# A change to a kernel

A Trainium2 kernel in Tile. Each change is traced through the code before it is run; then its result is given, and at the end why.

## The inputs

The reference program's inputs, by name, type and shape:

~~~text
L0_attn_x: float32 [4, 1024, 256]
L0_attn_wq: float32 [256, 256]
L0_attn_w_down: float32 [256, 128]
L0_attn_wk_up: float32 [128, 256]
L0_attn_wv_up: float32 [128, 256]
L0_attn_wo: float32 [256, 256]
L0_ffn_q_nw: float32 [255, 256]
L0_ffn_q_nb: float32 [255]
L0_ffn_q_w1: float32 [256, 256, 16]
L0_ffn_q_b1: float32 [256, 16]
L0_ffn_q_w2: float32 [256, 16, 256]
L0_ffn_q_b2: float32 [256, 256]
L0_ffn_k_nw: float32 [255, 256]
L0_ffn_k_nb: float32 [255]
L0_ffn_k_w1: float32 [256, 256, 16]
L0_ffn_k_b1: float32 [256, 16]
L0_ffn_k_w2: float32 [256, 16, 256]
L0_ffn_k_b2: float32 [256, 256]
L0_ffn_v_nw: float32 [255, 256]
L0_ffn_v_nb: float32 [255]
L0_ffn_v_w1: float32 [256, 256, 16]
L0_ffn_v_b1: float32 [256, 16]
L0_ffn_v_w2: float32 [256, 16, 256]
L0_ffn_v_b2: float32 [256, 256]
L0_ffn_f_nw: float32 [255, 256]
L0_ffn_f_nb: float32 [255]
L0_ffn_f_w1: float32 [256, 256, 16]
L0_ffn_f_b1: float32 [256, 16]
L0_ffn_f_w2: float32 [256, 16, 256]
L0_ffn_f_b2: float32 [256, 256]
~~~

## The kernel

This version passes the check below. Parts that the changes do not touch are left out, as marked.

~~~python
import math
from contextlib import ExitStack, contextmanager
from itertools import chain, islice
import numpy as np
import concourse.bacc as bacc
import concourse.bass as bass
import concourse.tile as tile
from concourse import mybir
from concourse._compat import with_exitstack
from concourse.bass_utils import run_bass_kernel_spmd
from concourse.bass_types import dram_disjoint_views
from concourse.masks import make_identity, make_upper_triangular
F32 = mybir.dt.float32
BF16 = mybir.dt.bfloat16
I32 = mybir.dt.int32
AF = mybir.ActivationFunctionType
ALU = mybir.AluOpType
AX = mybir.AxisListType
PSUM = bass.MemoryType.PSUM
DRAM = bass.MemoryType.DRAM
P = 128
B, T, E = 4, 1024, 256
NTOK = B * T
NT = NTOK // P
TPB = T // P
KC = E // P
DEPTH = 8
NODES = 2**DEPTH - 1
LEAVES = 2**DEPTH
LW = 16
EPB = P // LW
NBLK = LEAVES // EPB
BLK_LEVEL = 5
NGRP = (NTOK - NBLK) // P + NBLK
GCOL = 64
NSLOT = NGRP * P
FFFS = ("q", "k", "v", "f")
XW = E + 1
GT = 4
GTOK = GT * P
H = 16
HD = E // H
HPAD = 32
LAT = E // 2
PAGE = 64
NEG = -1.0e30
C_JC, C_G, C_B, C_N2, C_EID, C_PID = 0, 32, 96, 128, 256, 257
C_COLS = 258
def bc(ap, axis, n):
    v = ap.unsqueeze(axis)
    shape = list(v.shape)
    shape[axis] = n
    return v.to_broadcast(shape)
@with_exitstack
def macaron_kernel(ctx: ExitStack, tc: tile.TileContext, a: dict, out: bass.AP):
    nc = tc.nc
    const = ctx.enter_context(tc.tile_pool(name="const", bufs=1))
    resid = ctx.enter_context(tc.tile_pool(name="resid", bufs=1))
    dram = ctx.enter_context(tc.tile_pool(name="dram", bufs=1, space=DRAM))
    psum = {}
    @contextmanager
    def banks(pairs, singles, few=0):
        with ExitStack() as es:
            for key, bufs in (("two", pairs), ("big", singles), ("sm", few)):
                if bufs:
                    psum[key] = es.enter_context(
                        tc.tile_pool(name=f"p{key}", bufs=bufs, space=PSUM, reuse_waits="tile")
                    )
            if not few:
                psum["sm"] = psum["big"]
            yield
    n_psum = [0]
    def bank(key, shape):
        n_psum[0] += 1
        tag = "big" if psum[key] is psum["big"] else key
        return psum[key].tile(shape, F32, tag=tag, name=f"{key}{n_psum[0]}")
    def two(shape):
        return bank("two", shape)
    def big(shape):
        return bank("big", shape)
    def sm(shape):
        return bank("sm", shape)
    xres = resid.tile([P, NT, E], F32, name="xres")
    moments = [resid.tile([P, NT, 2], F32, name=f"moments{i}") for i in range(2)]
    xn = None
    ident = const.tile([P, P], F32, name="ident")
    make_identity(nc, ident)
    tri = const.tile([P, P], BF16, name="tri")
    make_upper_triangular(nc, tri, 1.0, diag=False)
    ones = const.tile([P, P], BF16, name="ones")
    nc.gpsimd.memset(ones, 1.0)
    cst = const.tile([P, C_COLS], F32, name="cst")
    nc.sync.dma_start(cst, a["cst"])
    pid = cst[:, C_PID : C_PID + 1]
    eid = const.tile([P, P], F32, name="eid")
    for e in range(EPB):
        nc.vector.memset(eid[:, e * LW : (e + 1) * LW], float(e))
    nwT = const.tile([P, KC, len(FFFS), 2 * P], F32, name="nwT")
    thr = const.tile([P, len(FFFS), 2], F32, name="thr")
    anc = const.tile([P, 2, LEAVES], BF16, name="anc")
    oneb = const.tile([P, 2], F32, name="oneb")
    leafs = const.tile([P, 2, NBLK + 2], BF16, name="leafs")
    mod32 = const.tile([P, 1], F32, name="mod32")
    with tc.tile_pool(name="nodes", bufs=2) as np_, banks(0, 8):
        nc.vector.memset(nwT[:, :, :, NODES:], 0.0)
        nc.vector.memset(thr, 0.0)
        for f, nm in enumerate(FFFS):
            pt = [sm([P, 2 * P]) for _ in range(KC)]
            for r in range(2):
                n = min(P, NODES - r * P)
                nw = np_.tile([P, E], F32, name="nw", bufs=8)
                nc.sync.dma_start(nw[:n], a[f"{nm}_nw"][r * P : r * P + n, :])
# ... lines 113 to 115 left out
                for c in range(KC):
                    nc.tensor.transpose(
                        pt[c][:, r * P : r * P + n], nw[:n, c * P : (c + 1) * P], ident[:n, :n]
                    )
            for c in range(KC):
                nc.vector.tensor_copy(nwT[:, c, f, :NODES], pt[c][:, :NODES])
        nc.vector.tensor_scalar_mul(thr, thr, -1.0)
        row = np_.tile([P, LEAVES], F32, name="row", bufs=1)
        nc.vector.tensor_scalar_mul(row[:, :P], cst[:, C_N2 : C_N2 + P], 0.5)
        nc.vector.tensor_scalar_add(row[:, P:], row[:, :P], float(P))
        num = np_.tile([P, 2], F32, name="num", bufs=1)
# ... lines 127 to 129 left out
        t1 = np_.tile([P, 1], F32, name="t1", bufs=1)
        for q in range(1, 4):
            nc.vector.tensor_scalar(t1, pid, 32.0 * q, -32.0, ALU.is_ge, ALU.mult)
            nc.vector.tensor_add(mod32, mod32, t1)
        nc.vector.tensor_add(mod32, mod32, pid)
        for r in range(2):
            wid = np_.tile([P, 1], F32, name="wid")
            lvl = np_.tile([P, 1], F32, name="lvl")
            nc.vector.memset(wid, float(LEAVES))
            nc.vector.memset(lvl, 1.0)
            for k in range(1, DEPTH + 1):
                for dst, step in ((wid, -(2.0 ** (DEPTH - k))), (lvl, 2.0 ** (k - 1))):
                    nc.vector.tensor_scalar(
                        t1, num[:, r : r + 1], 2.0**k - 1.0, step, ALU.is_ge, ALU.mult
                    )
                    nc.vector.tensor_add(dst, dst, t1)
            lo = np_.tile([P, 1], F32, name="lo")
# ... lines 147 to 149 left out
            part = np_.tile([P, LEAVES], F32, name="part")
            sign = np_.tile([P, LEAVES], F32, name="sign")
# ... lines 152 to 158 left out
        keep = np_.tile([P, 1], F32, name="keep", bufs=1)
        nc.vector.tensor_scalar(keep, pid, float(P - 1), None, ALU.is_lt)
        nc.vector.tensor_scalar(anc[:, 1, :], anc[:, 1, :], keep, None, ALU.mult)
        for r in range(2):
# ... lines 163 to 170 left out
            by = np_.tile([P, NBLK + 1], F32, name="by")
# ... lines 172 to 176 left out
            blk = np_.tile([P, 1], F32, name="blk")
# ... lines 178 to 181 left out
    for nm in FFFS[:3]:
        xs.append(dram.tile([NSLOT, XW], F32, name=f"xs_{nm}"))
        osrt.append(dram.tile([NSLOT, E], F32, name=f"os_{nm}"))
    xs.append(xs[0])
    osrt.append(osrt[0])
    zero = const.tile([P, XW], F32, name="zero")
    nc.vector.memset(zero, 0.0)
    def rows_moments(pool, dst, src):
        st = pool.tile([P, 6], F32, name="bn_st", tag="bn_st")
        nc.vector.bn_stats(st, src)
        nc.vector.bn_aggr(dst, st)
    def both_norms(pool, var, n):
        r = pool.tile([P, n], F32, name="ln_r", tag="ln_r")
# ... lines 195 to 197 left out
        s = pool.tile([P, n], F32, name="sd_r", tag="sd_r")
# ... lines 199 to 205 left out
    def transposed(pool, src, nm, bufs=None):
        pt = sm([P, KC, P])
        for c in range(KC):
            nc.tensor.transpose(pt[:, c, :], src[:, c * P : (c + 1) * P], ident)
        dst = pool.tile([P, KC, P], F32, name=nm, tag=nm, bufs=bufs)
        nc.scalar.copy(dst, pt)
        return dst
    def x_of(t):
        return xn[:, t, 1 : 1 + E]
    def row_of(f, t):
        lo = 1 - f % 2
        return xn[:, t, lo : lo + XW]
    def leaf_col(f):
        return 0 if f % 2 else E + 1
    def route(pool, f, t, oh, acc, leaf):
        xT = pool.tile([P, KC, GTOK], F32, name="xT", tag="xT")
# ... lines 222 to 230 left out
        bits = pool.tile([P, 2, GTOK], BF16, name="bits", tag="bits")
# ... lines 232 to 243 left out
        hot = pool.tile([P, 2, GTOK], BF16, name="hot", tag="hot")
# ... lines 245 to 271 left out
        nc.vector.tensor_copy(xn[:, t : t + GT, lc : lc + 1], pr[:, :, NBLK + 1 :])
    def routes(pool, f, oh, acc, leaf, before):
        n = NT // GT
        live = {}
        before(0)
        for k in range(n + 3):
            for j in (k - 1, k - 3, k, k - 2):
                if 0 <= j < n:
                    if j == k:
                        live[k] = route(pool, f, k * GT, oh, acc, leaf)
                    next(live[j], None)
            if k + 1 < n:
                before(k + 1)
    def place(pool, oh, acc, slot, gblk, sel):
        pc = sm([P, NBLK])
        nc.tensor.matmul(pc, ones, acc[:, NT], start=True, stop=True)
        cnt = pool.tile([P, NBLK], F32, name="cnt", tag="cnt")
        nc.vector.tensor_copy(cnt, pc)
        m1 = pool.tile([P, NBLK, NT], BF16, name="m1", tag="m1")
# ... lines 291 to 293 left out
        ng = pool.tile([P, NBLK], F32, name="ng", tag="ng")
        nc.vector.tensor_reduce(ng, m1, AX.X, ALU.add)
        gend = pool.tile([P, NBLK], F32, name="gend", tag="gend")
        onesf = cst[:, C_B + 1 : C_B + 2].to_broadcast([P, NBLK])
        nc.vector.tensor_tensor_scan(gend, onesf, ng, 0.0, ALU.mult, ALU.add)
        first = pool.tile([P, NBLK], F32, name="first", tag="first")
        nc.vector.tensor_sub(first, gend, ng)
        nc.vector.tensor_scalar_mul(first, first, float(P))
        for h in range(2):
# ... lines 303 to 306 left out
            row = pool.tile([P, NT // 2, NBLK], F32, name="row", tag="row")
            nc.vector.tensor_tensor(row, pr, bc(first, 1, NT // 2), ALU.add)
            nc.vector.tensor_tensor(row, row, oh[:, ts_, :], ALU.mult)
            sf = pool.tile([P, NT // 2], F32, name="sf", tag="sf", bufs=2)
            nc.vector.tensor_reduce(sf, row, AX.X, ALU.add)
            nc.vector.tensor_copy(slot[h], sf)
        gb = pool.tile([P, GCOL], F32, name="gb", tag="gb")
        for h in range(2):
            gs = slice(h * GCOL // 2, (h + 1) * GCOL // 2)
            m2 = pool.tile([P, GCOL // 2, NBLK], BF16, name="m2", tag="m1")
# ... lines 317 to 323 left out
    def slot_of(slot, t):
        h, i = divmod(t, NT // 2)
        return slot[h][:, i : i + 1]
    def scatter(f, slot):
        views = dram_disjoint_views(xs[f], NT)
        for t in range(NT):
            nc.gpsimd.indirect_dma_start(
                out=views[t],
                out_offset=bass.IndirectOffsetOnAxis(ap=slot_of(slot, t), axis=0),
                in_=row_of(f, t),
                in_offset=None,
            )
    def load_second(pool, f):
        w2 = pool.tile([P, NBLK, E], F32, name=f"w2_{FFFS[f]}", tag="w2")
        nc.sync.dma_start(w2, a[f"{FFFS[f]}_w2"].rearrange("(b e) l d -> (e l) b d", e=EPB))
        return w2
    def load_first(pool, f, w1, b1p):
        nm = FFFS[f]
        b1 = pool.tile([3 * NBLK, P], F32, name=f"b1_{nm}", tag="b1")
# ... lines 343 to 355 left out
        def load(hf, c):
            raw = pool.tile([P, P, LW], F32, name=f"raw_{nm}{hf}{c}", tag="raw", bufs=2)
            nc.sync.dma_start(raw, a[f"{nm}_w1"][hf * P : (hf + 1) * P, c * P : (c + 1) * P])
            return raw
# ... lines 360 to 378 left out
    PRE = 4
    REGS = 16
    def leaves(pool, f, w1, w2, b1p, sel, gblk, func):
        x0, lf = (1, 0) if f % 2 else (0, E)
        blk = {}
        def load(g):
            xg = pool.tile([P, XW], F32, name="xg", tag="xg", bufs=PRE + 2)
            nc.sync.dma_start(xg, xs[f][g * P : (g + 1) * P, :])
            return xg
        def turn(xg):
            pa = sm([P, KC, P])
            for c in range(KC):
                nc.tensor.transpose(pa[:, c, :], xg[:, x0 + c * P : x0 + (c + 1) * P], ident)
            xT = pool.tile([P, KC, P], F32, name="xgT", tag="xgT", bufs=3)
            nc.vector.tensor_copy(xT, pa)
            return xT
        def hidden(g, xg, xT):
# ... lines 396 to 413 left out
            hm = pool.tile([P, P], F32, name="hm", tag="hm", bufs=3)
# ... lines 415 to 418 left out
        def active(hm):
            pt = sm([P, P])
            nc.tensor.transpose(pt, hm, ident)
            hid = pool.tile([P, P], F32, name="hid", tag="hid", bufs=3)
            nc.scalar.activation(hid, pt, func)
            return hid
        def result(g, hid):
            po = sm([P, E])
            nc.tensor.matmul(po, hid, w2[:, bass.ds(blk.pop(g), 1), :], start=True, stop=True)
            og = pool.tile([P, E], F32, name="og", tag="og", bufs=4)
            nc.scalar.copy(og, po)
            nc.sync.dma_start(osrt[f][g * P : (g + 1) * P, :], og)
# ... lines 431 to 444 left out
    def fetch(pool, f, t, slot, bufs=3):
        y = pool.tile([P, E], F32, name=f"y_{FFFS[f]}", tag=f"y_{FFFS[f]}", bufs=bufs)
        nc.gpsimd.indirect_dma_start(
            out=y,
            out_offset=None,
            in_=osrt[f],
            in_offset=bass.IndirectOffsetOnAxis(ap=slot_of(slot, t), axis=0),
        )
        return y
    def fetch_b2(pool, f, t, leaf, bufs=3):
        b2 = pool.tile([P, E], F32, name=f"b2_{FFFS[f]}", tag=f"b2_{FFFS[f]}", bufs=bufs)
        nc.gpsimd.indirect_dma_start(
            out=b2,
            out_offset=None,
            in_=a[f"{FFFS[f]}_b2"],
            in_offset=bass.IndirectOffsetOnAxis(ap=leaf[:, t : t + 1], axis=0),
        )
        return b2
    def score(pool, qT, kT, i):
        ps = two([P, T])
        for n0 in range(0, T, 512):
# ... lines 466 to 473 left out
        mx = pool.tile([P, 1], F32, name="mx", tag="mx")
        nc.vector.tensor_reduce(mx, ps, AX.X, ALU.max)
        nc.vector.tensor_scalar_mul(mx, mx, -1.0 / math.sqrt(E))
        pr = pool.tile([P, T], F32, name="pr", tag="pr")
        rs = pool.tile([P, 1], F32, name="rs", tag="rs")
        nc.scalar.activation(pr, ps, AF.Exp, bias=mx, scale=1.0 / math.sqrt(E), accum_out=rs)
        nc.vector.reciprocal(rs, rs)
        return pr, rs
    def weigh(pool, vb, t, pr, rs):
        pT = pool.tile([P, TPB, P], F32, name="pT", tag="pT")
        hb = TPB // 2
        for h, copy in enumerate((nc.vector.tensor_copy, nc.scalar.copy)):
            pt = sm([P, hb, P])
            for j in range(hb):
                n0 = (h * hb + j) * P
                nc.tensor.transpose(pt[:, j, :], pr[:, n0 : n0 + P], ident)
            copy(pT[:, h * hb : (h + 1) * hb], pt)
        po = sm([P, E])
        for j in range(TPB):
            nc.tensor.matmul(po, pT[:, j, :], vb[:, j, :], start=(j == 0), stop=(j == TPB - 1))
        nc.vector.scalar_tensor_tensor(x_of(t), po, rs, x_of(t), ALU.mult, ALU.add)
    def ffn(first: bool, last: bool):
        nonlocal xn
        def drain(*gens):
            for g in gens:
                for _ in g:
                    pass
        def stage(es, name, bufs, side="left"):
            return es.enter_context(
                tc.tile_pool(name=name, bufs=bufs, side=side, reuse_waits="tile")
            )
        with ExitStack() as es:
            xn = stage(es, "xnp", 1).tile([P, NT, E + 2], F32, name="xn")
            idx = stage(es, "idx", 1)
            slot, leaf, gblk, sel, b1p = [], [], [], [], []
            for nm in FFFS:
                slot.append(
                    [idx.tile([P, NT // 2], I32, name=f"slot_{nm}{h}") for h in range(2)]
                )
                leaf.append(idx.tile([P, NT], I32, name=f"leaf_{nm}"))
                gblk.append(idx.tile([1, GCOL], I32, name=f"gblk_{nm}"))
                sel.append(idx.tile([3 * NBLK, GCOL], BF16, name=f"sel_{nm}"))
                b1p.append(idx.tile([3 * NBLK, P], BF16, name=f"b1p_{nm}"))
            def hots_of(pool, f, bufs):
                nm = FFFS[f]
                oh = pool.tile([P, NT, NBLK], BF16, name=f"oh_{nm}", tag="oh", bufs=bufs)
                acc = pool.tile([P, NT + 1, NBLK], BF16, name=f"acc_{nm}", tag="acc", bufs=bufs)
                nc.vector.memset(acc[:, 0], 0.0)
                return oh, acc
            qs = ExitStack()
            with ExitStack() as ws, banks(0, 8):
                wp, raw, lp = stage(ws, "w", 1), stage(ws, "raw", 1), stage(ws, "leaves", 2)
                def w1_of(f):
                    return wp.tile([P, KC, NBLK, P], F32, name=f"w1_{FFFS[f]}", tag="w1")
                with ExitStack() as hs:
                    hp, pp = stage(hs, "head", 2), stage(hs, "place", 1)
                    scale = None
                    if first:
                        mom = hp.tile([P, NT, 2], F32, name="mom", bufs=1)
# ... lines 533 to 570 left out
                    hot = hots_of(pp, 1, 2)
                    routes(hp, 1, *hot, leaf[1], lambda k: drain(islice(build, 3)))
                    drain(build)
                    place(pp, *hot, slot[1], gblk[1], sel[1])
                    scatter(1, slot[1])
                    drain(leaves(lp, 0, w1, w2, b1p[0], sel[0], gblk[0], AF.Relu))
                    w2 = load_second(wp, 1)
                    w1 = w1_of(1)
                    build = load_first(raw, 1, w1, b1p[1])
                    next(build)
                    hot = hots_of(pp, 2, 2)
                    routes(hp, 2, *hot, leaf[2], lambda k: drain(islice(build, 3)))
                    drain(build)
                    place(pp, *hot, slot[2], gblk[2], sel[2])
                    scatter(2, slot[2])
                    drain(leaves(lp, 1, w1, w2, b1p[1], sel[1], gblk[1], AF.Relu))
                w2 = load_second(wp, 2)
                w1 = w1_of(2)
                build = load_first(raw, 2, w1, b1p[2])
                hot_f = hots_of(stage(es, "hot_f", 1, "right"), 3, 1)
                head = stage(qs, "qk", 1, "right")
                early = stage(ws, "early", 2)
                qT0 = head.tile([P, KC, T], F32, name="qT0")
                kT0 = head.tile([P, KC, T], F32, name="kT0")
                def turned(pool, f, t, dst, bufs=3):
                    y, b2 = fetch(pool, f, t, slot[f], bufs), fetch_b2(pool, f, t, leaf[f], bufs)
                    yield
                    nc.vector.tensor_add(y, y, b2)
                    pt = sm([P, KC, P])
                    for c in range(KC):
                        nc.tensor.transpose(pt[:, c, :], y[:, c * P : (c + 1) * P], ident)
                    nc.scalar.copy(dst, pt)
                def first_batch():
                    for f, dst in ((1, kT0), (0, qT0)):
                        for i in range(TPB):
                            yield turned(early, f, i, dst[:, :, i * P : (i + 1) * P], 2)
                drain(build)
                coming, gen = [], first_batch()
                for k, _ in enumerate(leaves(lp, 2, w1, w2, b1p[2], sel[2], gblk[2], AF.Relu)):
                    if k % 3 == 0:
                        coming.append(next(gen, iter(())))
                        for g in coming[-2:]:
                            next(g, None)
                drain(*coming)
                for g in gen:
                    drain(g)
            with qs, ExitStack() as ats, banks(2, 4):
                ap = stage(ats, "attn", 2)
                ready = {}
                def values(b):
                    vb = ap.tile([P, TPB, E], F32, name="vb", tag="vb")
                    for i in range(TPB):
                        t = b * TPB + i
                        y, b2 = fetch(ap, 2, t, slot[2]), fetch_b2(ap, 2, t, leaf[2])
                        nc.vector.tensor_add(vb[:, i, :], y, b2)
                    return vb
                def gather(b):
                    qT = ap.tile([P, KC, T], F32, name="qT", tag="qT")
                    kT = ap.tile([P, KC, T], F32, name="kT", tag="kT")
                    vb = ap.tile([P, TPB, E], F32, name="vb", tag="vb")
                    ready[b] = qT, kT, vb
                    for i in range(TPB):
                        t = b * TPB + i
                        for f, dst in ((0, qT), (1, kT)):
                            drain(turned(ap, f, t, dst[:, :, i * P : (i + 1) * P]))
                        y, b2 = fetch(ap, 2, t, slot[2]), fetch_b2(ap, 2, t, leaf[2])
                        nc.vector.tensor_add(vb[:, i, :], y, b2)
                        yield
                ready[0] = qT0, kT0, values(0)
                late = None
                paths = []
                for b in range(B):
                    ahead = gather(b + 1) if b + 1 < B else iter(())
                    qT, kT, vb = ready.pop(b)
                    for i in range(TPB):
                        now = b * TPB + i, vb, *score(ap, qT, kT, i)
                        next(ahead, None)
                        if late:
                            t, v, *pr = late
                            weigh(ap, v, t, *pr)
                            for path in paths:
                                next(path, None)
                            if t % GT == GT - 1:
                                paths.append(route(ap, 3, t - GT + 1, *hot_f, leaf[3]))
                        late = now
                    drain(ahead)
                t, v, *pr = late
                weigh(ap, v, t, *pr)
                drain(*paths, route(ap, 3, t - GT + 1, *hot_f, leaf[3]))
            with ExitStack() as fs, banks(0, 8):
                wp, raw = stage(fs, "w_f", 1), stage(fs, "raw_f", 1)
                pp, lp, ep = stage(fs, "place_f", 1), stage(fs, "leaves_f", 2), stage(fs, "end", 2)
                w1 = wp.tile([P, KC, NBLK, P], F32, name="w1_f", tag="w1")
                build = load_first(raw, 3, w1, b1p[3])
                next(build)
                w2 = load_second(wp, 3)
                place(pp, *hot_f, slot[3], gblk[3], sel[3])
                scatter(3, slot[3])
                drain(build)
                def settle():
                    for t in range(NT):
                        b2 = fetch_b2(ep, 3, t, leaf[3], bufs=4)
                        yield
                        for add in (x_of(t), b2):
                            nc.vector.scalar_tensor_tensor(
                                xres[:, t, :], add, 0.5, xres[:, t, :], ALU.mult, ALU.add
                            )
                        yield
                settling = settle()
                for _ in leaves(lp, 3, w1, w2, b1p[3], sel[3], gblk[3], AF.Gelu):
                    next(settling, None)
                drain(settling)
                for t in range(NT):
                    y = fetch(ep, 3, t, slot[3], bufs=4)
                    nc.vector.scalar_tensor_tensor(
                        xres[:, t, :], y, 0.5, xres[:, t, :], ALU.mult, ALU.add
                    )
                    if last:
                        nc.sync.dma_start(
                            out[t // TPB, (t % TPB) * P : (t % TPB + 1) * P, :], xres[:, t, :]
                        )
                    else:
                        rows_moments(ep, moments[0][:, t, :], xres[:, t, :])
    def attention():
        QB = 4
        QN = QB * P
        MROW, PROW = HD, HD + 1
        with ExitStack() as es:
            es.enter_context(banks(0, 6, 2))
            wp = es.enter_context(tc.tile_pool(name="aw", bufs=1, reuse_waits="tile"))
            ap = es.enter_context(tc.tile_pool(name="mla", bufs=2, reuse_waits="tile"))
            wq = wp.tile([P, KC, E], F32, name="wq_sb")
            nc.sync.dma_start(wq, a["wq"].rearrange("(c p) n -> p c n", p=P))
            wd = wp.tile([P, KC, LAT], F32, name="wd_sb")
            nc.sync.dma_start(wd, a["w_down"].rearrange("(c p) n -> p c n", p=P))
            wkv = wp.tile([P, 2, E], F32, name="wkv_sb")
            nc.sync.dma_start(wkv[:, 0, :], a["wk_up"])
            nc.sync.dma_start(wkv[:, 1, :], a["wv_up"])
            wo = wp.tile([P, KC, E], F32, name="wo_sb")
            nc.sync.dma_start(wo, a["wo"].rearrange("(c p) n -> p c n", p=P))
            rope = wp.tile([P, TPB, 2, HD], F32, name="rope_sb")
            nc.sync.dma_start(rope, a["rope"])
            kpad = wp.tile([P, H, HPAD], F32, name="kpad")
            qpad = wp.tile([P, H, HPAD], F32, name="qpad")
            mpad = wp.tile([P, H, HPAD], F32, name="mpad")
            for pad in (kpad, qpad, mpad):
                nc.vector.memset(pad, 0.0)
            nc.vector.memset(kpad[:, :, MROW : MROW + 1], 1.0)
            qhide = wp.tile([P, TPB, TPB], F32, name="qhide")
            khide = wp.tile([P, TPB, TPB], F32, name="khide")
            for hide in (qhide, khide):
                nc.vector.memset(hide, 0.0)
            for i in range(TPB):
                nc.vector.memset(qhide[:PAGE, i, i : i + 1], NEG)
                nc.vector.memset(khide[PAGE:, i, i : i + 1], 1.0)
            vpads = []
            for n in range(2):
                v = wp.tile([P, TPB, H, HPAD], F32, name=f"vpad{n}")
                nc.gpsimd.memset(v, 0.0)
                nc.gpsimd.memset(v[:, :, :, HD : HD + 1], 1.0)
                vpads.append(v)
            def rotate(dst, src, i):
                s2 = src.rearrange("p h (w s) -> p h w s", s=2)
                tmp = ap.tile([P, H, HD], F32, name="rtmp", tag="rtmp", bufs=1)
                t2 = tmp.rearrange("p h (w s) -> p h w s", s=2)
                sn = rope[:, i, 1, :].rearrange("p (w s) -> p w s", s=2)
                nc.vector.tensor_tensor(dst[:, :, :HD], src, bc(rope[:, i, 0, :], 1, H), ALU.mult)
                for s in range(2):
                    nc.vector.tensor_tensor(
                        t2[:, :, :, s], s2[:, :, :, 1 - s], bc(sn[:, :, s], 1, H), ALU.mult
                    )
                nc.gpsimd.tensor_add(dst[:, :, :HD], dst[:, :, :HD], tmp)
                hide = qhide if dst is qpad else khide
                nc.gpsimd.tensor_copy(dst[:, :, PROW : PROW + TPB], bc(hide[:, i, :], 1, H))
            def heads_out(src):
                pt = sm([P, H // 4, P])
                for hg in range(H // 4):
                    nc.tensor.transpose(
                        pt[:, hg, :],
                        src[:, 4 * hg : 4 * hg + 4, :].rearrange("p h d -> p (h d)"),
                        ident,
                    )
                return pt
            mv = moments[0]
            rstd = wp.tile([P, NT], F32, name="rstd")
            nc.vector.tensor_scalar_add(rstd, mv[:, :, 1], 1e-5)
            nc.scalar.activation(rstd, rstd, AF.Sqrt)
            nc.vector.reciprocal(rstd, rstd)
            qTs, kTs = {}, {}
            def prepare(b, i):
                v, t = vpads[b % 2], b * TPB + i
                if i == 0:
                    qTs[b] = ap.tile([P, H // 4, T], F32, name="qTh", tag="qTh")
                    kTs[b] = ap.tile([P, H // 4, T], F32, name="kTh", tag="kTh")
                z = ap.tile([P, E], F32, name="z", tag="z")
                nc.vector.tensor_scalar(
                    z, xres[:, t, :], mv[:, t, 0:1], rstd[:, t : t + 1], ALU.subtract, ALU.mult
                )
                zT = transposed(ap, z, "zT")
                yield
                pl = sm([LAT, P])
                for c in range(KC):
                    nc.tensor.matmul(
                        pl, wd[:, c, :], zT[:, c, :], start=(c == 0), stop=(c == KC - 1)
                    )
                lat = ap.tile([LAT, P], F32, name="lat", tag="lat")
                nc.scalar.copy(lat, pl)
                yield
                pq = sm([P, H, HD])
                for c in range(KC):
                    nc.tensor.matmul(
                        pq, zT[:, c, :], wq[:, c, :], start=(c == 0), stop=(c == KC - 1)
                    )
                rotate(qpad, pq, i)
                yield
                pk = sm([P, 2, H, HD])
                nc.tensor.matmul(pk, lat, wkv, start=True, stop=True)
                rotate(kpad, pk[:, 0], i)
                nc.scalar.copy(v[:, i, :, :HD], pk[:, 1])
                yield
                nc.scalar.copy(qTs[b][:, :, i * P : (i + 1) * P], heads_out(qpad))
                yield
                nc.scalar.copy(kTs[b][:, :, i * P : (i + 1) * P], heads_out(kpad))
            mxs = {}
            def largest(b, i, hg, c, pair):
                qT, kT, w = qTs[b], kTs[b], (i + 1) * P
                if (b, i) not in mxs:
                    mxs[b, i] = ap.tile([P, 2, H], F32, name="mxh", tag="mxh")
                n0 = 512 * c
                n = min(512, w - n0)
                for u in range(2 * pair, 2 * pair + 2):
                    r, h = HPAD * u, 4 * hg + u
                    ps = big([P, 512])
                    nc.tensor.matmul(
                        ps[:, :n],
                        qT[r : r + HPAD, hg, i * P : (i + 1) * P],
                        kT[r : r + HPAD, hg, n0 : n0 + n],
                        start=True,
                        stop=True,
                    )
                    nc.vector.tensor_reduce(
                        mxs[b, i][:, c, h : h + 1], ps[:, :n], AX.X, ALU.max
                    )
            def guard(b, i):
                mx = mxs.pop((b, i))
                if i >= QB:
                    nc.vector.tensor_max(mx[:, 0], mx[:, 0], mx[:, 1])
                nc.gpsimd.tensor_scalar_mul(mpad[:, :, MROW], mx[:, 0], -1.0)
                yield
                q = qTs[b][:, :, i * P : (i + 1) * P]
                nc.vector.tensor_tensor(q, heads_out(mpad), q, ALU.add)
            def weights(b, qb, hg, j, pair, pTs):
                qT, kT = qTs[b], kTs[b]
                off = max(0, (j - QB * qb) * P)
                pT = ap.tile([P, 2, QN], F32, name="pTh", tag="pTh", bufs=6)
                for u in range(2):
                    r = HPAD * (2 * pair + u)
                    ps = big([P, 512])
                    nc.tensor.matmul(
                        ps[:, off:],
                        kT[r : r + HPAD, hg, j * P : (j + 1) * P],
                        qT[r : r + HPAD, hg, qb * QN + off : (qb + 1) * QN],
                        start=True,
                        stop=True,
                    )
                    nc.scalar.activation(
                        pT[:, u, off:], ps[:, off:], AF.Exp, scale=1.0 / math.sqrt(HD)
                    )
                pTs[j, pair] = pT
            def weigh(b, qb, hg, j, pTs, acc):
                off = max(0, (j - QB * qb) * P)
                for pair in range(2):
                    pT = pTs.pop((j, pair))
                    for u in range(2):
                        r = HPAD * (2 * pair + u)
                        nc.tensor.matmul(
                            acc[r : r + HPAD, off:],
                            vpads[b % 2][:, j, 4 * hg + 2 * pair + u, :],
                            pT[:, u, off:],
                            start=(j == 0),
                            stop=(j == QB * qb + QB - 1),
                        )
            def finish(b, i, ou, n):
                pt = sm([P, H, HPAD])
                for hg in range(H // 4):
                    nc.tensor.transpose(
                        pt[:, 4 * hg : 4 * hg + 4, :].rearrange("p h d -> p (h d)"),
                        ou[:, hg, n * P : (n + 1) * P],
                        ident,
                    )
                rs = ap.tile([P, H], F32, name="rsh", tag="rsh")
                nc.vector.reciprocal(rs, pt[:, :, HD])
                o = ap.tile([P, H, HD], F32, name="o", tag="o", bufs=1)
                nc.vector.tensor_tensor(o, pt[:, :, :HD], bc(rs, 2, HD), ALU.mult)
                yield 1.5
                oT = transposed(ap, o.rearrange("p h d -> p (h d)"), "oT")
                yield 0.5
                px = sm([P, E])
                for c in range(KC):
                    nc.tensor.matmul(
                        px, oT[:, c, :], wo[:, c, :], start=(c == 0), stop=(c == KC - 1)
                    )
                t = b * TPB + i
                nc.vector.tensor_add(xres[:, t, :], px, xres[:, t, :])
                rows_moments(ap, moments[1][:, t, :], xres[:, t, :])
            def scores_stream():
                tiles = [(b, i) for b in range(B) for i in range(TPB)]
                for _ in prepare(*tiles[0]):
                    pass
                guarding = iter(())
                for (b, i), after in zip(tiles, [*tiles[1:], None]):
                    ahead = prepare(*after) if after else iter(())
                    for hg in range(H // 4):
                        for c in range(-(-(i + 1) * P // 512)):
                            largest(b, i, hg, c, 0)
                            yield
                            largest(b, i, hg, c, 1)
                            next(ahead, None)
                            if hg:
                                next(guarding, None)
                            yield
                    for _ in ahead:
                        pass
                    for _ in guarding:
                        pass
                    guarding = guard(b, i)
                    next(guarding)
                    if i % QB == QB - 1:
                        for _ in guarding:
                            pass
            def weights_stream():
                ways_out = iter(())
                for b in range(B):
                    for qb in range(TPB // QB):
                        ou = ap.tile([P, H // 4, QN], F32, name="ou", tag="ou", bufs=2)
                        for hg in range(H // 4):
                            acc = sm([P, QN])
                            pTs = {}
                            last = QB * qb + QB - 1
                            for j in range(last + 1):
                                weights(b, qb, hg, j, 1, pTs)
                                yield
                                weights(b, qb, hg, j, 0, pTs)
                                if j:
                                    weigh(b, qb, hg, j - 1, pTs, acc)
                                next(ways_out, None)
                                yield
                            weigh(b, qb, hg, last, pTs, acc)
                            nc.scalar.copy(ou[:, hg, :], acc)
                        for _ in ways_out:
                            pass
                        ways_out = chain(*[finish(b, QB * qb + n, ou, n) for n in range(QB)])
                for _ in ways_out:
                    pass
            LAG = 64
            ss, ws = scores_stream(), weights_stream()
            for n in range(384 + LAG):
                if n < 384:
                    next(ss)
                if n >= LAG:
                    next(ws)
            for stream in (ss, ws):
                for _ in stream:
                    pass
    ffn(first=True, last=False)
    attention()
    ffn(first=False, last=True)
def _constants():
    p = np.arange(P, dtype=np.float32)[:, None]
    cst = np.zeros((P, C_COLS), np.float32)
    cst[:, C_JC : C_JC + NT] = np.arange(NT) * P
# ... lines 942 to 945 left out
    cst[:, C_PID : C_PID + 1] = p
    inv = 1.0 / 10000.0 ** (np.arange(0, HD, 2, dtype=np.float32) / HD)
    ang = np.outer(np.arange(T, dtype=np.float32), inv)
    cos, sin = np.cos(ang).astype(np.float32), np.sin(ang).astype(np.float32)
    tab = np.stack([np.repeat(cos, 2, 1), np.stack([-sin, sin], -1).reshape(T, HD)], 1)
    rope = np.ascontiguousarray(tab.reshape(TPB, P, 2, HD).transpose(1, 0, 2, 3))
    return {"cst": cst, "rope": rope}
_NAMES = {f"L0_attn_{n}": n for n in ("x", "wq", "w_down", "wk_up", "wv_up", "wo")}
_NAMES |= {
    f"L0_ffn_{f}_{n}": f"{f}_{n}" for f in FFFS for n in ("nw", "nb", "w1", "b1", "w2", "b2")
}
def kernel(**inputs):
# ... lines 958 to 960 left out
    aps = {
        n: nc.dram_tensor(f"in_{n}", v.shape, mybir.dt.from_np(v.dtype), kind="ExternalInput").ap()
        for n, v in arrays.items()
    }
    out = nc.dram_tensor("out_0", (B, T, E), F32, kind="ExternalOutput").ap()
    with tile.TileContext(nc) as tc:
        macaron_kernel(tc, aps, out)
    r = run_bass_kernel_spmd(nc, [{f"in_{n}": v for n, v in arrays.items()}], core_ids=[0])
    return r.results[0]["out_0"]
~~~

## The check

Each version is built for the chip and then run in the instruction-level simulator with its race detector on. The run must end, and the outputs must be finite and agree with the reference within bounds. A version can fail by a data race, a semaphore race, a deadlock, NaN or inf, wrong values, a read of memory that it has not written, or a refusal by the build. The simulator fills memory that was never written with NaN and refuses most reads of bytes that still belong to an earlier tile. Tile gives a tile its slot at its first write; tiles of one tag take their slots in the order in which the code first writes them, while other ready work may be reordered; a deadlock over slots is found when the kernel is built.

## Change 1, to the kernel above

~~~diff
--- before.py
+++ after.py
@@ -1,6 +1,6 @@
 import math
 from contextlib import ExitStack, contextmanager
-from itertools import chain, islice
+from itertools import islice
 import numpy as np
 import concourse.bacc as bacc
 import concourse.bass as bass
@@ -712,8 +712,8 @@
             nc.sync.dma_start(rope, a["rope"])
             kpad = wp.tile([P, H, HPAD], F32, name="kpad")
             qpad = wp.tile([P, H, HPAD], F32, name="qpad")
-            mpad = wp.tile([P, H, HPAD], F32, name="mpad")
-            for pad in (kpad, qpad, mpad):
+            mpads = [wp.tile([P, QB, 4, HPAD], F32, name=f"mpad{n}") for n in range(2)]
+            for pad in (kpad, qpad, *mpads):
                 nc.vector.memset(pad, 0.0)
             nc.vector.memset(kpad[:, :, MROW : MROW + 1], 1.0)
             qhide = wp.tile([P, TPB, TPB], F32, name="qhide")
@@ -791,15 +791,17 @@
                 nc.scalar.copy(qTs[b][:, :, i * P : (i + 1) * P], heads_out(qpad))
                 yield
                 nc.scalar.copy(kTs[b][:, :, i * P : (i + 1) * P], heads_out(kpad))
-            mxs = {}
-            def largest(b, i, hg, c, pair):
-                qT, kT, w = qTs[b], kTs[b], (i + 1) * P
-                if (b, i) not in mxs:
-                    mxs[b, i] = ap.tile([P, 2, H], F32, name="mxh", tag="mxh")
+            mxs, outs = {}, {}
+            def maxima(b, hg):
+                if (b, hg) not in mxs:
+                    mxs[b, hg] = ap.tile([P, TPB, 2, 4], F32, name="mxh", tag="mxh")
+                return mxs[b, hg]
+            def largest(b, hg, i, c, pair):
+                qT, kT = qTs[b], kTs[b]
                 n0 = 512 * c
-                n = min(512, w - n0)
+                n = min(512, (i + 1) * P - n0)
                 for u in range(2 * pair, 2 * pair + 2):
-                    r, h = HPAD * u, 4 * hg + u
+                    r = HPAD * u
                     ps = big([P, 512])
                     nc.tensor.matmul(
                         ps[:, :n],
@@ -809,20 +811,25 @@
                         stop=True,
                     )
                     nc.vector.tensor_reduce(
-                        mxs[b, i][:, c, h : h + 1], ps[:, :n], AX.X, ALU.max
-                    )
-            def guard(b, i):
-                mx = mxs.pop((b, i))
-                if i >= QB:
-                    nc.vector.tensor_max(mx[:, 0], mx[:, 0], mx[:, 1])
-                nc.gpsimd.tensor_scalar_mul(mpad[:, :, MROW], mx[:, 0], -1.0)
+                        maxima(b, hg)[:, i, c, u : u + 1], ps[:, :n], AX.X, ALU.max
+                    )
+            def guard(b, hg, qb):
+                mx = maxima(b, hg)[:, qb * QB : (qb + 1) * QB]
+                if qb:
+                    nc.vector.tensor_max(mx[:, :, 0], mx[:, :, 0], mx[:, :, 1])
+                nc.gpsimd.tensor_scalar_mul(mpads[qb][:, :, :, MROW], mx[:, :, 0], -1.0)
                 yield
-                q = qTs[b][:, :, i * P : (i + 1) * P]
-                nc.vector.tensor_tensor(q, heads_out(mpad), q, ALU.add)
-            def weights(b, qb, hg, j, pair, pTs):
+                pt = sm([P, QB, P])
+                for n in range(QB):
+                    nc.tensor.transpose(
+                        pt[:, n, :], mpads[qb][:, n].rearrange("p h d -> p (h d)"), ident
+                    )
+                q = qTs[b][:, hg, qb * QN : (qb + 1) * QN]
+                nc.vector.tensor_tensor(q, pt.rearrange("p n t -> p (n t)"), q, ALU.add)
+            def weights(b, hg, qb, j, pair):
                 qT, kT = qTs[b], kTs[b]
                 off = max(0, (j - QB * qb) * P)
-                pT = ap.tile([P, 2, QN], F32, name="pTh", tag="pTh", bufs=6)
+                pT = ap.tile([P, 2, QN], F32, name="pTh", tag="pTh", bufs=5)
                 for u in range(2):
                     r = HPAD * (2 * pair + u)
                     ps = big([P, 512])
@@ -836,35 +843,41 @@
                     nc.scalar.activation(
                         pT[:, u, off:], ps[:, off:], AF.Exp, scale=1.0 / math.sqrt(HD)
                     )
-                pTs[j, pair] = pT
-            def weigh(b, qb, hg, j, pTs, acc):
+                return pT
+            def weigh(b, hg, qb, j, pTs, acc):
                 off = max(0, (j - QB * qb) * P)
                 for pair in range(2):
-                    pT = pTs.pop((j, pair))
                     for u in range(2):
                         r = HPAD * (2 * pair + u)
                         nc.tensor.matmul(
                             acc[r : r + HPAD, off:],
                             vpads[b % 2][:, j, 4 * hg + 2 * pair + u, :],
-                            pT[:, u, off:],
+                            pTs[pair][:, u, off:],
                             start=(j == 0),
                             stop=(j == QB * qb + QB - 1),
                         )
-            def finish(b, i, ou, n):
-                pt = sm([P, H, HPAD])
-                for hg in range(H // 4):
+            def level(b, hg, qb, acc):
+                ou = ap.tile([P, QN], F32, name="ou", tag="ou")
+                nc.scalar.copy(ou, acc)
+                yield
+                if b not in outs:
+                    outs[b] = ap.tile([P, TPB, H, HD], F32, name="o", tag="o")
+                pt = sm([P, QB, 4, HPAD])
+                for n in range(QB):
                     nc.tensor.transpose(
-                        pt[:, 4 * hg : 4 * hg + 4, :].rearrange("p h d -> p (h d)"),
-                        ou[:, hg, n * P : (n + 1) * P],
-                        ident,
-                    )
-                rs = ap.tile([P, H], F32, name="rsh", tag="rsh")
-                nc.vector.reciprocal(rs, pt[:, :, HD])
-                o = ap.tile([P, H, HD], F32, name="o", tag="o", bufs=1)
-                nc.vector.tensor_tensor(o, pt[:, :, :HD], bc(rs, 2, HD), ALU.mult)
-                yield 1.5
-                oT = transposed(ap, o.rearrange("p h d -> p (h d)"), "oT")
-                yield 0.5
+                        pt[:, n].rearrange("p h d -> p (h d)"), ou[:, n * P : (n + 1) * P], ident
+                    )
+                rs = ap.tile([P, QB, 4], F32, name="rsh", tag="rsh")
+                nc.vector.reciprocal(rs, pt[:, :, :, HD])
+                nc.vector.tensor_tensor(
+                    outs[b][:, qb * QB : (qb + 1) * QB, 4 * hg : 4 * hg + 4, :],
+                    pt[:, :, :, :HD],
+                    bc(rs, 3, HD),
+                    ALU.mult,
+                )
+            def finish(b, i):
+                oT = transposed(ap, outs[b][:, i].rearrange("p h d -> p (h d)"), "oT")
+                yield
                 px = sm([P, E])
                 for c in range(KC):
                     nc.tensor.matmul(
@@ -873,64 +886,88 @@
                 t = b * TPB + i
                 nc.vector.tensor_add(xres[:, t, :], px, xres[:, t, :])
                 rows_moments(ap, moments[1][:, t, :], xres[:, t, :])
-            def scores_stream():
-                tiles = [(b, i) for b in range(B) for i in range(TPB)]
-                for _ in prepare(*tiles[0]):
-                    pass
-                guarding = iter(())
-                for (b, i), after in zip(tiles, [*tiles[1:], None]):
-                    ahead = prepare(*after) if after else iter(())
-                    for hg in range(H // 4):
-                        for c in range(-(-(i + 1) * P // 512)):
-                            largest(b, i, hg, c, 0)
-                            yield
-                            largest(b, i, hg, c, 1)
-                            next(ahead, None)
-                            if hg:
-                                next(guarding, None)
-                            yield
-                    for _ in ahead:
+            UNIT, LAG = 12, 10
+            by_width = [
+                (1, 0), (0, 0), (3, 0), (4, 0), (5, 0), (6, 0),
+                (7, 0), (2, 0), (5, 1), (4, 1), (7, 1), (6, 1),
+            ]
+            by_tile = [(i, c) for i in range(TPB) for c in range(1 + i // QB)]
+            units = [(b, hg) for b in range(B) for hg in range(H // 4)]
+            ways = [(qb, j) for qb in range(TPB // QB) for j in range(QB * (qb + 1))]
+            def in_turn(gens, wide):
+                live = []
+                gens = iter(gens)
+                while True:
+                    while len(live) < wide:
+                        g = next(gens, None)
+                        if g is None:
+                            break
+                        live.append(g)
+                    if not live:
+                        return
+                    g = live.pop(0)
+                    if next(g, g) is not g:
+                        live.append(g)
+                    yield
+            urgent, ways_out = [], []
+            acc, behind = None, None
+            prep = iter(())
+            for n in range(len(units) * UNIT + LAG):
+                first = n < UNIT
+                if n % (4 * UNIT) == LAG + 1 and n // (4 * UNIT) + 1 < B:
+                    b = n // (4 * UNIT) + 1
+                    prep = in_turn([prepare(b, i) for i in range(TPB)], 2)
+                s = w = None
+                if n < len(units) * UNIT:
+                    s = (*units[n // UNIT], *(by_tile if first else by_width)[n % UNIT])
+                    if first and s[3] == 0:
+                        for _ in prepare(0, s[2]):
+                            pass
+                if n >= LAG:
+                    m = n - LAG
+                    w = (*units[m // UNIT], *ways[m % UNIT])
+                pTs = [None, None]
+                for wave in range(2):
+                    if w:
+                        pTs[1 - wave] = weights(*w, 1 - wave)
+                    if s:
+                        largest(*s, wave)
+                    if wave == 0:
+                        if behind:
+                            (b, hg, qb, j), pTb = behind
+                            if j == 0:
+                                acc = sm([P, QN])
+                            weigh(b, hg, qb, j, pTb, acc)
+                            if j == QB * qb + QB - 1:
+                                urgent.append(level(b, hg, qb, acc))
+                                next(urgent[-1])
+                                if qb and hg == H // 4 - 1:
+                                    ways_out.append(
+                                        in_turn([finish(b, i) for i in range(TPB)], 2)
+                                    )
+                        next(prep, None)
+                        if n % 3 == 0:
+                            next(prep, None)
+                    elif urgent:
+                        next(urgent.pop(0), None)
+                    elif ways_out:
+                        next(ways_out[0], None)
+                behind = (w, pTs) if w else None
+                if s:
+                    at = (7, 11) if not first else (3, 11)
+                    for qb in range(2):
+                        if n % UNIT == at[qb]:
+                            g = guard(*s[:2], qb)
+                            next(g)
+                            urgent.insert(0, g)
+                if n % (4 * UNIT) == 4 * UNIT - 1:
+                    for _ in prep:
                         pass
-                    for _ in guarding:
-                        pass
-                    guarding = guard(b, i)
-                    next(guarding)
-                    if i % QB == QB - 1:
-                        for _ in guarding:
-                            pass
-            def weights_stream():
-                ways_out = iter(())
-                for b in range(B):
-                    for qb in range(TPB // QB):
-                        ou = ap.tile([P, H // 4, QN], F32, name="ou", tag="ou", bufs=2)
-                        for hg in range(H // 4):
-                            acc = sm([P, QN])
-                            pTs = {}
-                            last = QB * qb + QB - 1
-                            for j in range(last + 1):
-                                weights(b, qb, hg, j, 1, pTs)
-                                yield
-                                weights(b, qb, hg, j, 0, pTs)
-                                if j:
-                                    weigh(b, qb, hg, j - 1, pTs, acc)
-                                next(ways_out, None)
-                                yield
-                            weigh(b, qb, hg, last, pTs, acc)
-                            nc.scalar.copy(ou[:, hg, :], acc)
-                        for _ in ways_out:
-                            pass
-                        ways_out = chain(*[finish(b, QB * qb + n, ou, n) for n in range(QB)])
-                for _ in ways_out:
-                    pass
-            LAG = 64
-            ss, ws = scores_stream(), weights_stream()
-            for n in range(384 + LAG):
-                if n < 384:
-                    next(ss)
-                if n >= LAG:
-                    next(ws)
-            for stream in (ss, ws):
-                for _ in stream:
+            (b, hg, qb, j), pTb = behind
+            weigh(b, hg, qb, j, pTb, acc)
+            ways_out.append(in_turn([finish(b, i) for i in range(TPB)], 3))
+            for g in [*urgent, level(b, hg, qb, acc), *ways_out]:
+                for _ in g:
                     pass
     ffn(first=True, last=False)
     attention()
~~~

### Trace

1. Hunks, in order.
 - Import: `chain` is dropped. Its only printed use was `weights_stream`, which is removed.
 - Pads: `mpad` becomes `mpads`, two tiles [P,4,4,32], zeroed.
 - `maxima`/`largest`: tag `mxh` is now [P,8,2,4] per (b, hg).
 - `guard`: per (b, hg, qb), one `sm` bank [P,4,128].
 - `weights`/`weigh`: `pTh` goes from 6 slots to 5, and the tiles are passed as a list.
 - `level`: `ou` is [P,512]. Tag `o`, now [P,8,16,16], is kept per b in `outs`, with the pool default of 2 slots.
 - `finish`: reads `outs[b]`; uses `oT` and `sm`.
 - Driver: one loop of 16*12+10 = 202 trips. `in_turn`, `urgent`, `ways_out` and `prep` replace the two streams.

2. Shapes and operands. `mpads[qb][:, :, :, MROW]` is [P,4,4], and so is `mx[:, :, 0]`. GpSimd touches only SBUF there. The `guard` bank is 4*128*4 = 2048 B, one bank. In `level`, pt[:, :, :, :16], `bc(rs, 3, HD)` and the `outs` slice are all [P,4,4,16]. These are legal: only one VectorE input is in PSUM.

3. SBUF bytes per partition in attention.
 - const: 512+256+256+1056+512+8192+32+1024+32+160+32+1056 = 13120.
 - resid: 32768+512 = 33280.
 - aw: weights and rope 8192, kpad and qpad 4096, mpads 4096, hides 512, vpads 32768, rstd 128, giving 49792.
 - mla: rtmp 1024, qTh 32768, kTh 32768, z 2048, zT 2048, lat 1024, mxh 512, pTh 20480, ou 4096, rsh 128, o 16384, oT 2048, bn_st 64, giving 115392.
 - Total 211584, against about 208 KiB usable (the Trainium skill's SBUF page). The printed tiles fit by about 1,200 B.

4. Are maxima complete before `guard`? In `by_width`, tiles 1, 0, 3 and 2 are done by index 7, where the qb 0 guard starts. Index 11 completes every (i, 1), where the qb 1 guard starts. In the first unit `by_tile` has tiles 0 to 3 done at index 3. For unit u, guard's second half runs at 12u+8 (at n = 4 in the first unit) and 12u+12 in wave 1, while weights start at 12u+10 (qb 0) and 12u+14 (qb 1). `urgent.insert(0, g)` puts each guard at the head, so the order closes.

5. `pTh` slots: two tiles are behind and one new tile is written before `weigh` reads the two. The fourth comes in wave 1. Five slots suffice.

6. `prepare(b+1)` against b-1's operands. It begins at n = 48b+11. The last `weights` of b-1 is at n = 48b+9 and its `weigh` is at 48b+10. Slots of `qTh`, `kTh` and `vpads[(b+1)%2]` therefore have no later reader in code. `for _ in prep` at n%48 == 47 completes it before `largest` of b+1. This also closes.

7. `in_turn([prepare(b, i) ...], 2)` runs two generators in alternation. Do they share anything? Segment 3 writes `rotate(qpad, pq, i)`, segment 4 writes `rotate(kpad, ...)`, segment 5 reads `heads_out(qpad)` and segment 6 reads `heads_out(kpad)`. `qpad` and `kpad` are single tiles. By hand, with live = [p0, p1]: p0 s1, p1 s1, p0 s2, p1 s2, p0 s3 (qpad = tile 0), p1 s3 (qpad = tile 1), p0 s4, p1 s4 (kpad = tile 1), p0 s5. At p0 s5 the columns of tile 0 in `qTs[b]` receive tile 1's queries. p0 s6 does the same for keys. After p0 ends, p2 is taken in, p1 s6 ends, and p2 and p3 go in step again. So for b = 1, 2 and 3 each even tile holds its odd neighbour's q and k. Tile orders these accesses as the code has them, so this is no race but finite wrong values.

8. PSUM `sm` has two slots. `acc` holds one through a group; each other user writes and evacuates its bank within one segment. `level` issues `nc.scalar.copy(ou, acc)` directly after the last `weigh`, before the next `acc`. Taken alone, that demand fits two slots.

9. Lifetime of tag `o`. `outs[b]` is first written by the second half of `level(b, 0, 0)`, and its readers are `finish(b, i)`. Who advances those? The loop has `next(ways_out[0], None)`. `ways_out` is only appended to; no printed line pops it. Group b's generator is appended at n = 48(b+1)+10:
 - b = 0 at n = 58: index 0, advanced in wave 1 whenever `urgent` is empty.
 - b = 1 at n = 106: index 1.
 - b = 2 at n = 154: index 2.
 When index 0 is exhausted, `next(..., None)` returns None on every later trip and index 1 never moves. Its first segment is reached only in the closing `for g in [*urgent, level(...), *ways_out]`.

10. Slots for `o`. `outs[0]` and `outs[1]` take the two. `outs[2]` is first written near n = 110. `finish(0)` needs 16 segments from n = 58, with few urgent trips between, so it is over by then and `outs[2]` gets its slot. `outs[3]` is first written at `level(3,0,0)`: w index 144+3 is at n = 157, its `weigh` is at n = 158, and the second half of `level` follows in wave 1. The slots then belong to `outs[1]` and `outs[2]`, whose `finish` readers all lie after the loop, at n > 201.

11. Could reordering run `finish(1)` first and free the slot? `finish(1)` starts with `transposed`, which first writes an `sm` tile, and `sm` tiles are first written in code order. `level(3,0,0)`'s `pt` keeps its bank until its `tensor_tensor` writes `outs[3]`, which waits for the `o` slot. The other bank passes through the next `acc` and guards, then goes to the `pt` of `level(3,0,1)`, which also needs `outs[3]`. Both `sm` banks are then held. The next `acc`, and everything behind it including `finish(1)`'s bank, cannot be written. The cycle is `outs[3]` → release of `outs[1]` → `finish(1)` → an `sm` bank → the write into `outs[3]`. It holds on every schedule.

12. Remaining: at the end `behind` holds the last w, and `weigh` precedes the closing `level`. `ways_out[-1]` is drained after it. With width 3, `oT` has two slots, and each generator's first segment takes one until its second segment. A third `oT` would be written before the first is read by its matmuls: f0 s1, f1 s1, f2 s1, f0 s2. f2's `oT` waits for f0's matmuls, which first need f0's `px` bank. f2's `transposed` bank precedes that and is evacuated only into the waiting `oT`, while the other `sm` bank stays free for `px`. This one need not lock.

13. Weighing. Two faults stand: swapped q/k tiles for b ≥ 1 (step 7), and the slot cycle on tag `o` (steps 9 to 11). The cycle is certain and is met when the kernel is built, before any value is computed. The forecast is a deadlock over slots found by the build, with the wrong values behind it never reached.

Verdict before the run: it deadlocks (chance of passing: 2 in 100).

### Result

The version deadlocked.

~~~text
DeadlockException: Deadlock detected!
Tile o_18548 (needed by I-18556, InstTensorTensor from kernel.py::872) is waiting for a slot of tag 'o' (without tag= or offset=, a tile's tag is its name) of pool 'mla' (bufs=2); all of that tag's slots are held by o_14635, o_16652.
Tile sm3098_18828 (needed by I-18829, InstMatmult from kernel.py::852) is waiting for a slot of tag 'sm' of pool 'psm' (bufs=2); all of that tag's slots are held by sm3026_18549, sm3093_18807.
Tile pTh_18866 (needed by I-18869, InstActivation from kernel.py::843) is waiting for a slot of tag 'pTh' (without tag= or offset=, a tile's tag is its name) of pool 'mla' (bufs=5); all of that tag's slots are held by pTh_18775, pTh_18794, pTh_18815, pTh_18833, pTh_18848.
Tile big3118_18909 (needed by I-18910, InstMatmult from kernel.py::806) is waiting for a slot of tag 'big' of pool 'pbig' (bufs=6); all of that tag's slots are held by big3107_18867, big3108_18870, big3112_18886, big3113_18889, big3116_18903, big3117_18906.
If the tiles on a line above must be live at the same time, raise bufs= for their tag or give some of them another tag.
  line 1003, in kernel: with tile.TileContext(nc) as tc:
~~~

## Trying a fix

Steps 9 to 11 hold: `o_18548` is `outs[3]`, while `o_14635` and `o_16652` are `outs[1]` and `outs[2]`, kept by the unpopped `ways_out[0]`. The `sm`, `pTh` and `big` lines queue behind it. Step 7's shared `qpad` and `kpad` fault is mended too.

~~~diff
--- before.py
+++ after.py
@@ -917,5 +917,5 @@
                 if n % (4 * UNIT) == LAG + 1 and n // (4 * UNIT) + 1 < B:
                     b = n // (4 * UNIT) + 1
-                    prep = in_turn([prepare(b, i) for i in range(TPB)], 2)
+                    prep = in_turn([prepare(b, i) for i in range(TPB)], 1)
                 s = w = None
                 if n < len(units) * UNIT:
@@ -952,5 +952,6 @@
                         next(urgent.pop(0), None)
                     elif ways_out:
-                        next(ways_out[0], None)
+                        if next(ways_out[0], ways_out) is ways_out:
+                            ways_out.pop(0)
                 behind = (w, pTs) if w else None
                 if s:
~~~

Popping an exhausted queue lets `finish(1)` run from about n = 106 and end before `outs[3]` is written at n = 158. Width 1 keeps the 48 segments of `prepare`, with each pad read before the next tile overwrites it, and adds no bytes, where second pads would exceed the roughly 1,200 B left. The closing width of 3 over two `oT` slots stays a small risk, as does the tight SBUF total with unprinted lines. Chance of passing: 86 in 100.

The patched version passed the check.

The pass confirms that the two hunks together end the build's deadlock and give values within bounds; no run tested either alone, and the patched version was not run on a chip. Popping the spent head cures the slot fault without added order. Width 1 mends the swap that step 7 derives from the code, and gives up the change's two-way interleave of `prepare`. A second pair of pads would keep that interleave, but does not fit.

## Why change 1 failed

The deciding rule comes from the check's text: a tile gets its slot at its first write, and tiles of one tag are first written in code order, so a reader can never run if it first needs a later tile of a full tag whose holders wait for the slot that this reader would free. Before the change, `finish` wrote and read its `o` in one generator, and `for _ in ways_out` drained every old generator before `ways_out` was replaced. Each `prepare` was likewise drained before the next began, which protected `qpad` and `kpad`.

On a chip. The build stops while the instructions are being ordered, so no program exists and nothing reaches a chip.

The trace in hindsight. Steps 9 to 11 decided it and hold. The recounts agree: 202 trips, 211584 bytes, appends at n = 58, 106 and 154. The swap of step 7 follows from the code, but the build stopped before any values, and the patched version removes it together with the deadlock, so no run shows it alone. The closing width of 3, the slot doubt of step 12, stands unchanged in the patched version, so it does not lock there. The verdict of a deadlock rests on printed lines.

To carry over. When generators are queued and advanced by index, check that an exhausted head is removed. Then compare the first write of each tile with the trips at which the readers of the earlier tiles that hold its tag's slots really run. Where generators take turns, check too that none overwrites a shared tile between another's write of it and that other's read.
